# A change to a kernel

A Trainium2 kernel in Tile. Each change is traced through the code before it is run; then its result is given, and at the end why.

## The inputs

The reference program's inputs, by name, type and shape:

~~~text
L0_attn_inputs: float32 [1, 2048, 1024]
L0_attn_conv_w: float32 [3, 1024, 768]
L0_attn_conv_b: float32 [768]
L0_attn_wq: float32 [256, 16, 64]
L0_attn_bq: float32 [16, 64]
L0_attn_wk: float32 [256, 16, 64]
L0_attn_bk: float32 [16, 64]
L0_attn_wv: float32 [256, 16, 64]
L0_attn_bv: float32 [16, 64]
L0_attn_wo: float32 [16, 64, 256]
L0_attn_bo: float32 [256]
L0_attn_proj_w: float32 [256, 1024]
L0_attn_proj_b: float32 [1024]
L0_ffn_weight: float32 [1024, 1024]
L0_ffn_bias: float32 [1024]
L0_ffn_gate_w: float32 [8, 1024]
L0_ffn_in_channel_scale: float32 [8, 1024]
L0_ffn_out_channel_scale: float32 [8, 1024]
~~~

## The kernel

This version passes the check below.

~~~python
from contextlib import ExitStack
import concourse.bass as bass
import concourse.tile as tile
from concourse import mybir
from concourse.bass import ds, ts
from concourse.masks import make_identity
from concourse._compat import with_exitstack
F32 = mybir.dt.float32
F32R = mybir.dt.float32r
DRAM = bass.MemoryType.DRAM
AF = mybir.ActivationFunctionType
ALU = mybir.AluOpType
AX = mybir.AxisListType
PSUM = bass.MemoryType.PSUM
P = 128
NB = 512
EPS = 1e-5
NEG_INF = -1.0e9
@with_exitstack
def kernel_body(
    ctx: ExitStack,
    tc: tile.TileContext,
    x: bass.AP,
    conv_w: bass.AP,
    conv_b: bass.AP,
    wq: bass.AP,
    bq: bass.AP,
    wk: bass.AP,
    bk: bass.AP,
    wv: bass.AP,
    bv: bass.AP,
    wo: bass.AP,
    bo: bass.AP,
    proj_w: bass.AP,
    proj_b: bass.AP,
    weight_t: bass.AP,
    bias: bass.AP,
    gate_t: bass.AP,
    ics: bass.AP,
    ocs: bass.AP,
    out: bass.AP,
):
    nc = tc.nc
    T, D = x.shape
    E = ics.shape[0]
    W, HE = wq.shape
    DH = 64
    NT = T // P
    DC = D // P
    NW = conv_w.shape[0]
    WC = W // P
    NHP = HE // P
    NG = T // NB
    BPG = NB // P
    NH2 = D // NB
    QC = 32
    QSCALE = 1.0 / (DH**0.5)
    def pool(stack, name, bufs, **kw):
        return stack.enter_context(tc.tile_pool(name=name, bufs=bufs, reuse_waits="tile", **kw))
    const = pool(ctx, "const", 1)
    spill = pool(ctx, "spill", 1, space=DRAM)
    small = pool(ctx, "small", 4)
    banks = {n: pool(ctx, f"ps_{n}", 2, space=PSUM) for n in ("mm", "acc", "tr", "sm")}
    def bank(kind, shape, name):
        return banks[kind].tile(shape, F32, name=name, tag=kind)
    fw = pool(ctx, "fw", 1)
    tables = fw.tile([P, NB], F32R, name="tables")
    assert NH2 == 2 and 16 * E == P
    hbias = fw.tile([P, D], F32, name="hbias")
    b1 = ctx.enter_context(ExitStack())
    cwp = pool(b1, "cwp", 6)
    ve = pool(b1, "ve", 1)
    wins = b1.enter_context(ExitStack())
    xwp = pool(wins, "xwp", 2, side="right")
    ring = b1.enter_context(ExitStack())
    sw = pool(ring, "sw1", 1, side="right").tile([P, DC, D], F32R, name="sw")
    xring = pool(ring, "xring", 8, side="right")
    xnp = pool(ring, "xnp", 3, side="right")
    x1 = {}
    def load_x(t):
        x1[t] = xring.tile([P, D], F32, name=f"x1_{t}", tag="x1")
        nc.sync.dma_start(out=x1[t], in_=x[ts(t, P), :])
    def pin(ins):
        tc.keep_in_program_order(ins)
    ident = const.tile([P, P], F32, name="ident")
    make_identity(nc, ident)
    nhalf = const.tile([P, 1], F32, name="nhalf")
    nc.gpsimd.memset(nhalf, -0.5)
    gate_sb = const.tile([P, DC, QC], F32, name="gate_sb")
    nc.gpsimd.memset(gate_sb, 0.0)
    fold = const.tile([P, E], F32, name="fold")
    lower = const.tile([P, 1], F32, name="lower")
    sides = const.tile([P, 1], F32, name="sides")
    def small_constants():
        nc.vector.tensor_copy(fold, ident[:, 0:E])
        for j in range(1, 4):
            nc.vector.tensor_tensor(fold, fold, ident[:, ds(j * QC, E)], ALU.add)
        half = ident.rearrange("p (g h j) -> p g h j", g=4, h=2)[:, :, 1, :]
        nc.vector.tensor_reduce(lower, half, AX.XY, ALU.add)
        nc.vector.tensor_scalar(sides, lower, -2.0, 1.0, ALU.mult, ALU.add)
    def table_loads(tmp):
        raw = tmp[:, 0, 0:NB]
        for n, src in enumerate((ics, ocs)):
            for h in range(NH2):
                nc.gpsimd.dma_start(
                    out=raw[ts(2 * n + h, QC), :],
                    in_=src[:, ts(h, NB)].unsqueeze(0).broadcast_to([4, E, NB]),
                )
        return raw
    def lower_terms(raw):
        nc.vector.tensor_scalar(raw, raw, lower, None, ALU.mult)
    def table_terms(raw, upper):
        nc.vector.scalar_tensor_tensor(tables, upper.bitcast(F32), sides, raw, ALU.mult, ALU.add)
    conv_b_sb = const.tile([P, NW], F32, name="conv_b_sb")
    bq_sb = const.tile([P, NHP], F32, name="bq_sb")
    bk_sb = const.tile([P, NHP], F32, name="bk_sb")
    bv_sb = const.tile([P, NHP], F32, name="bv_sb")
    bo_sb = const.tile([P, WC], F32, name="bo_sb")
    def normalize(dst, src, name, pinned=False, on_vector=False):
        sums_of(dst, src, name, pinned, on_vector)()
    def sums_of(dst, src, name, pinned=False, on_vector=False):
        stats = small.tile([P, NH2, 6], F32, name=f"st_{name}", tag="stats")
        for h in range(NH2):
            ins = nc.vector.bn_stats(out=stats[:, h, :], in_=src[:, ts(h, NB)])
            if pinned:
                pin(ins)
        mv = small.tile([P, 2], F32, name=f"mv_{name}", tag="mv")
        nc.vector.bn_aggr(out=mv, in_=stats)
        rstd = small.tile([P, 1], F32, name=f"rs_{name}", tag="rstd")
        nc.vector.tensor_scalar(rstd, mv[:, 1:2], EPS, None, ALU.add)
        nc.gpsimd.tensor_tensor(rstd, rstd, nhalf, ALU.pow)
        if on_vector:
            def by_vector():
                for h in range(on_vector):
                    cols = ts(h, D // on_vector)
                    nc.vector.tensor_scalar(dst[:, cols], src[:, cols], mv[:, 0:1], rstd, ALU.subtract, ALU.mult)
            return by_vector
        shift = small.tile([P, 1], F32, name=f"sh_{name}", tag="shift")
        nc.gpsimd.tensor_scalar(shift, mv[:, 0:1], rstd, -1.0, ALU.mult, ALU.mult)
        return lambda: nc.scalar.activation(dst, src, AF.Identity, bias=shift, scale=rstd)
    class Ffn:
        def __init__(self, name, sw, work, xnp, first, end, row, ahead, after, between, beside, kept=1, leave=None):
            self.behind = False
            self.kept, self.leave = kept, leave or (lambda t, h: None)
            self.name, self.sw, self.work, self.xnp, self.first, self.end = name, sw, work, xnp, first, end
            self.row, self.ahead, self.after, self.between, self.beside = row, ahead, after, between, beside
            self.xns, self.xnTs, self.lgps, self.routs, self.rTs, self.oscs, self.ys = ({} for _ in range(7))
        def norm(self, t, pinned=False, on_vector=False):
            for n in range(t, min(t + 2, self.end)):
                self.ahead(n)
            self.norm_sums(t, pinned, on_vector)()
        def norm_sums(self, t, pinned=False, on_vector=False):
            self.xns[t] = self.xnp.tile([P, D], F32, name=f"xn_{self.name}_{t}", tag="xn")
            return sums_of(self.xns[t], self.row(t), f"{self.name}_{t}", pinned, on_vector)
        def add_bias(self, t):
            nc.gpsimd.dma_start(out=self.row(t), in_=hbias, accum_op=ALU.add)
        def transpose(self, t, copies=(nc.scalar.copy, nc.scalar.copy)):
            xn = self.xns.pop(t)
            xnT = self.work.tile([P, DC, P], F32, name=f"xnT_{self.name}_{t}", tag="xnT", bufs=3)
            for h, copy in enumerate(copies):
                tr = bank("tr", [P, 4, P], f"tr_{self.name}_{t}_{h}")
                for c in range(4):
                    nc.tensor.transpose(tr[:, c, :], xn[:, ts(4 * h + c, P)], ident)
                copy(xnT[:, 4 * h : 4 * h + 4, :], tr)
            self.xnTs[t] = xnT
        def gate(self, t):
            xnT = self.xnTs[t]
            lgp = bank("sm", [P, P], f"lgp_{self.name}_{t}")
            for c in range(DC):
                nc.tensor.matmul(
                    lgp[ts(c % 4, QC), :],
                    lhsT=gate_sb[:, c, :],
                    rhs=xnT[:, c, :],
                    start=(c < 4),
                    stop=(c >= DC - 4),
                )
            lgs = small.tile([P, P], F32, name=f"lgs_{self.name}_{t}", tag="lgs", bufs=2)
            nc.scalar.copy(lgs, lgp)
            self.lgps[t] = lgs
        def route(self, t, beside=lambda: None):
            lg = bank("sm", [P, E], f"lg_{self.name}_{t}")
            nc.tensor.matmul(lg, lhsT=self.lgps.pop(t), rhs=fold, start=True, stop=True)
            nmax = small.tile([P, 1], F32, name=f"nm_{self.name}_{t}", tag="nmax")
            nc.vector.tensor_reduce(nmax, lg, AX.X, ALU.max, negate=True)
            rout = small.tile([P, E], F32, name=f"ro_{self.name}_{t}", tag="rout")
            rsum = small.tile([P, 1], F32, name=f"rsum_{self.name}_{t}", tag="rsum")
            nc.scalar.activation(rout, lg, AF.Exp, bias=nmax, accum_out=rsum)
            beside()
            nc.vector.reciprocal(rsum, rsum)
            rhl = small.tile([P, 8, 2, E], F32R, name=f"rhl_{self.name}_{t}", tag="rhl")
            copies = rout.unsqueeze(1).broadcast_to([P, 8, E])
            nc.vector.tensor_scalar(rhl[:, :, 0, :], copies, rsum, None, ALU.mult)
            nc.vector.scalar_tensor_tensor(
                rhl[:, :, 1, :], copies, rsum, rhl[:, :, 0, :].bitcast(F32), ALU.mult, ALU.subtract
            )
            self.routs[t] = rhl
        def turn(self, t):
            rt = bank("sm", [P, P], f"rt_{self.name}_{t}")
            nc.tensor.transpose(rt, self.routs.pop(t).bitcast(F32).rearrange("p a b e -> p (a b e)"), ident)
            rT = small.tile([P, P], F32R, name=f"rT_{self.name}_{t}", tag="rT", bufs=2)
            nc.vector.tensor_copy(rT, rt)
            self.rTs[t] = rT
        def scale(self, t, copy=nc.scalar.copy, out=False, lows=(nc.gpsimd, nc.gpsimd)):
            xnT, rT = self.xnTs.pop(t), self.rTs[t]
            yhl = self.work.tile([P, 2, DC, P], F32R, name=f"y_{self.name}_{t}", tag="y")
            scs = [bank("tr", [P, 4, P], f"is_{self.name}_{t}_{h}") for h in range(NH2)]
            for c in range(4):
                for h, sc in enumerate(scs):
                    nc.tensor.matmul(
                        sc[:, c, :],
                        lhsT=tables[ts(h, QC), ts(c, P)],
                        rhs=rT[ts(h, QC), :],
                        start=True,
                        stop=True,
                    )
            if out:
                self.out_scale(t)
            for h, sc in enumerate(scs):
                y = xnT[:, 4 * h : 4 * h + 4, :]
                nc.vector.tensor_tensor(y, y, sc, ALU.mult)
                yh, yl = (yhl[:, n, 4 * h : 4 * h + 4, :] for n in range(2))
                copy(yh, y)
                lows[h].tensor_tensor(yl, y, yh.bitcast(F32), ALU.subtract)
            self.ys[t] = yhl
        def out_scale(self, t):
            rT = self.rTs.pop(t)
            osc = self.work.tile([P, D], F32, name=f"os_{self.name}_{t}", tag="osc")
            pos = [bank("acc", [P, NB], f"po_{self.name}_{t}_{h}") for h in range(NH2)]
            for h, po in enumerate(pos):
                rows = ts(NH2 + h, QC)
                nc.tensor.matmul(po, lhsT=rT[rows, :], rhs=tables[rows, :], start=True, stop=True)
            for h, po in enumerate(pos):
                nc.scalar.mul(osc[:, ts(h, NB)], po, 0.5)
            self.oscs[t] = osc
        def main(self, t, *halves, beside={}, apart=DC):
            y, xrow = self.ys[t], self.row(t)
            pms = {h: bank("mm", [P, NB], f"pm_{self.name}_{t}_{h}") for h in halves}
            for c, h in [(c, h) for c in range(apart) for h in halves] + [
                (c, h) for h in halves for c in range(apart, DC)
            ]:
                if h == halves[0] and c in beside:
                    beside[c]()
                for n in range(2):
                    ins = nc.tensor.matmul(
                        pms[h],
                        lhsT=y[:, n, c, :],
                        rhs=self.sw[:, c, ts(h, NB)],
                        start=(c == 0 and n == 0),
                        stop=(c == DC - 1 and n == 1),
                    )
                    if self.behind:
                        pin(ins)
                        self.behind = False
                if c == DC - 1:
                    o, xt = self.oscs[t][:, ts(h, NB)], xrow[:, ts(h, NB)]
                    nc.vector.tensor_tensor(pms[h], pms[h], o, ALU.mult)
                    nc.vector.tensor_tensor(xt, xt, pms[h], ALU.add)
                    self.leave(t, h)
            if NH2 - 1 in pms:
                del self.ys[t], self.oscs[t]
        def fill(self):
            a = self.first
            return [
                lambda: [(self.norm(t, t > a), self.add_bias(t)) for t in range(a, a + 3)],
                lambda: self.on(self.transpose, a),
                lambda: self.on(self.gate, a),
                lambda: (self.on(self.route, a), self.on(self.transpose, a + 1)),
                lambda: (self.on(self.turn, a), self.on(self.gate, a + 1)),
                lambda: self.scale(a, out=True),
                lambda: (self.on(self.route, a + 1), self.on(self.transpose, a + 2)),
                lambda: (self.on(self.turn, a + 1), self.norm(a + 3, True), self.add_bias(a + 3)),
            ]
        def on(self, stage, t, *more):
            if self.first <= t < self.end:
                stage(t, *more)
        def run(self, first):
            self.behind = first > self.first
            for t in range(first, self.end):
                if t + 2 not in self.lgps:
                    self.on(self.gate, t + 2)
                if t + 1 < self.end:
                    self.scale(t + 1, out=True)
                self.main(t, 0, beside={DC // 2: lambda: self.on(self.route, t + 2)})
                self.on(self.transpose, t + 3)
                self.on(self.between, t - 2)
                self.on(self.norm, t + 4, t < self.kept)
                self.on(self.add_bias, t + 4)
                self.main(t, 1, beside={DC // 2: lambda: self.on(self.turn, t + 2)})
                self.on(self.after, t - 1)
                self.beside(t)
    NK = 8
    SCALES = (1.0, -2.0 / 9, -2.0 / 9, 1.0 / 90, 1.0 / 90, 1.0 / 180, 1.0 / 180, 1.0)
    PAIRS = ((1, 2), (3, 4), (5, 6))
    QT = 3 * P // 6
    NQ = -(-T // 6)
    TRIPLES = -(-NT // 3)
    SIZES = [min(QT, NQ - n * QT) for n in range(TRIPLES)]
    ROW = QT + 1
    LEFT, RIGHT = 5 * ROW - 1, QT
    AT = (LEFT, *(j * ROW for j in range(6)), 1)
    KEPT = (TRIPLES - 2, TRIPLES - 1)
    win_dram = [spill.tile([P, DC, 6 * ROW], F32, name=f"win_{n}") for n in range(KEPT[0])]
    x2, x2ns, xws = {}, {}, {}
    V = {k: ve.tile([P, DC, NQ], F32, name=f"v_{k}", tag=f"v{k}") for k in (0, NK - 1)}
    def next_x(t):
        if t not in x1:
            load_x(t)
    def window(n):
        if n not in xws:
            xws[n] = xwp.tile([P, DC, 6 * ROW], F32, name=f"xw_{n}", tag="xw")
            if SIZES[n] < QT:
                rows6 = xws[n].rearrange("p c (k q) -> p c k q", q=ROW)
                nc.gpsimd.memset(rows6[:, :, :, SIZES[n] - 1 :], 0.0)
            else:
                nc.gpsimd.memset(xws[n][:, :, 2 * ROW - 1 :: ROW], 0.0)
            if n == 0:
                nc.gpsimd.memset(xws[n][:, :, LEFT : LEFT + 1], 0.0)
        return xws[n]
    def norm_x2(t):
        x2_sums(t)()
    def x2_sums(t):
        xn = x2ns[t] = xnp.tile([P, D], F32, name=f"x2n_{t}", tag="xn")
        x2[t] = spill.tile([P, D], F32, name=f"x2_{t}")
        nc.sync.dma_start(out=x2[t], in_=x1[t])
        return sums_of(xn, x1.pop(t), f"x2_{t}", on_vector=2 * (t + 1 == NT))
    def transpose_x2(t):
        xn = x2ns.pop(t)
        n, third = divmod(t, 3)
        xw = window(n)
        at = third * P
        head = -at % 6
        tail = (at + P) % 6
        for h in range(DC // 4):
            tr = bank("acc", [P, 4, P], f"tr2_{t}_{h}")
            for c in range(4):
                nc.tensor.transpose(tr[:, c, :], xn[:, ts(4 * h + c, P)], ident)
            rows6 = xw[:, 4 * h : 4 * h + 4, :].rearrange("p c (k q) -> p c k q", q=ROW)
            q, whole = (at + head) // 6, (P - head - tail) // 6
            copy = nc.scalar.copy
            copy(
                rows6[:, :, :, ds(q, whole)],
                tr[:, :, head : P - tail].rearrange("p c (q k) -> p c k q", k=6),
            )
            if head:
                copy(rows6[:, :, 6 - head : 6, q - 1], tr[:, :, 0:head])
            if tail:
                copy(rows6[:, :, 0:tail, q + whole], tr[:, :, P - tail : P])
        if third == 2 or t + 1 == NT:
            end_transform(n, 0)
        if third == 0 and n > 0:
            nc.gpsimd.tensor_copy(xws[n - 1][:, :, RIGHT : RIGHT + 1], xw[:, :, 0:1])
            if n - 1 not in KEPT:
                store_window(n - 1)
        if t == NT - 3:
            window(TRIPLES - 1)
        if third == 2 and n + 1 < TRIPLES:
            nc.gpsimd.tensor_copy(window(n + 1)[:, :, LEFT : LEFT + 1], xw[:, :, LEFT + QT : LEFT + ROW])
    def tokens(xw, n):
        return [xw[:, :, ds(at, SIZES[n])] for at in AT]
    def columns(k, n):
        return V[k][:, :, ds(n * QT, SIZES[n])]
    def end_transform(n, k, pinned=False):
        d = tokens(xws[n], n)
        a, b, c, e = (d[0], d[2], d[4], d[6]) if k == 0 else (d[7], d[5], d[3], d[1])
        v = columns(k, n)
        kept = pin if pinned else lambda ins: None
        kept(nc.vector.tensor_tensor(v, c, b, ALU.subtract))
        kept(nc.vector.scalar_tensor_tensor(v, v, 5.25, a, ALU.mult, ALU.add))
        kept(nc.vector.tensor_tensor(v, v, e, ALU.subtract))
    def store_window(n):
        end_transform(n, NK - 1)
        nc.sync.dma_start(out=win_dram[n], in_=xws[n])
    def load_window(n, pl):
        xws[n] = pl.tile([P, DC, 6 * ROW], F32, name=f"xl_{n}", tag="xw")
        nc.scalar.dma_start(out=xws[n], in_=win_dram[n])
    VT = 3
    def transform(n, k, tf, into=columns):
        _, d1, d2, d3, d4, d5, d6, _ = tokens(xws[n], n)
        a, b = into(k, n), into(k + 1, n)
        tmp = tf.tile([P, DC, QT], F32, name=f"vt_{n}_{k}", tag="vt", bufs=VT)[:, :, 0 : SIZES[n]]
        f, even, odd, last = {
            1: (-4.25, 1.0, 1.0, 1.0),
            3: (-5.0, 0.25, 4.0, 0.5),
            5: (-1.25, 4.0, 0.25, 2.0),
        }[k]
        nc.vector.scalar_tensor_tensor(a, d4, f, d2, ALU.mult, ALU.add)
        nc.vector.scalar_tensor_tensor(a, a, even, d6, ALU.mult, ALU.add)
        nc.vector.scalar_tensor_tensor(tmp, d3, f, d1, ALU.mult, ALU.add)
        nc.vector.scalar_tensor_tensor(tmp, d5, odd, tmp, ALU.mult, ALU.add)
        nc.vector.scalar_tensor_tensor(b, tmp, -last, a, ALU.mult, ALU.add)
        nc.vector.scalar_tensor_tensor(a, tmp, last, a, ALU.mult, ALU.add)
    WORDER = [*range(2 * WC, NW), *range(2 * WC)]
    def beside(t):
        if t >= NT - 3:
            for i in (2 * (t - NT + 3), 2 * (t - NT + 3) + 1):
                load_g(WORDER[i], 0, pinned=True)
    gs, us, ms = {}, {}, {}
    def load_g(w, *taps, pinned=False):
        for j in taps:
            gs[w, j] = cwp.tile([P, DC, P], F32, name=f"g_{w}_{j}", tag="cw")
            ins = nc.sync.dma_start(out=gs[w, j], in_=conv_w[w, :, j])
            if pinned:
                pin(ins)
    qkv_dram = [spill.tile([P, T], F32, name=f"qkv_{w}") for w in range(NW)]
    def taps_begin(w, ks, up):
        b = up.tile([P, DC, P], F32, name=f"u_{w}_{ks[1]}", tag=f"u{ks[1]}")
        us.setdefault(w, {})[ks[1]] = b
        if ks[0] == 1:
            pin(nc.gpsimd.dma_start(out=b, in_=conv_w[w, :, 0]))
            nc.gpsimd.dma_start(out=b, in_=conv_w[w, :, 2], accum_op=ALU.add)
        else:
            four, one = (2, 0) if ks[0] == 3 else (0, 2)
            nc.scalar.mul(b, gs[w, four], 4.0)
            nc.gpsimd.dma_start(out=b, in_=conv_w[w, :, one], accum_op=ALU.add)
    def taps_end(w, ks, up):
        a = us[w][ks[0]] = up.tile([P, DC, P], F32, name=f"u_{w}_{ks[0]}", tag=f"u{ks[0]}")
        b = us[w][ks[1]]
        f = 1.0 if ks[0] == 1 else 2.0
        pin(nc.vector.scalar_tensor_tensor(a, gs[w, 1], f, b, ALU.mult, ALU.add))
        pin(nc.vector.scalar_tensor_tensor(b, gs[w, 1], -f, b, ALU.mult, ALU.add))
    turns = iter(range(NW * NK))
    accs = {}
    FIRST = 4 * QT
    def product_columns(w, k, uk, lo, hi):
        if (w, k) not in accs:
            accs[w, k] = bank(("mm", "acc")[next(turns) // 2 % 2], [P, NQ], f"cv_{w}_{k}")
        for c in range(DC):
            nc.tensor.matmul(
                accs[w, k][:, lo:hi],
                lhsT=uk[:, c, :],
                rhs=V[k][:, c, lo:hi],
                start=(c == 0),
                stop=(c == DC - 1),
            )
    def product(w, k, uk, mp):
        product_columns(w, k, uk, FIRST if (w, k) in accs else 0, NQ)
        acc = accs.pop((w, k))
        m = ms.setdefault(w, {})
        m[k] = mp.tile([P, NQ], F32, name=f"m_{w}_{k}", tag=f"m{k}", bufs=NW if k in (0, NK - 1) else 1)
        if k == 1:
            nc.scalar.activation(m[k], acc, AF.Identity, bias=conv_b_sb[:, w : w + 1], scale=SCALES[k])
        else:
            nc.scalar.mul(m[k], acc, SCALES[k])
    def conv_ends(mp, tf, up, xs):
        at0 = KEPT[0] * QT
        y6 = mp.tile([P, NQ, 6], F32, name="kept", tag="y6", bufs=1).rearrange("p q j -> p (q j)")
        kept = y6[:, 0 : 2 * DC * (NQ - at0)].rearrange("p (k c q) -> p k c q", k=2, c=DC)
        def aside(k, n):
            return kept[:, k - 5, :, ds(n * QT - at0, SIZES[n])]
        jobs = [
            *((n, k) for n in KEPT for k in (1, 3, 5)),
            *((n, k) for n in range(KEPT[0]) for k in (1, 3)),
        ]
        loads = {(KEPT[0], 5): (1, xwp), (KEPT[1], 5): (2, xwp), (0, 3): (3, xs)}
        load_window(0, xs)
        begun = WORDER[0]
        taps_begin(begun, PAIRS[2], up)
        for at in range(2 * NW):
            last, i = divmod(at, NW)
            w = WORDER[i]
            product(w, last * (NK - 1), gs[w, 2 * last], mp)
            if at == 0:
                for n in KEPT:
                    end_transform(n, NK - 1, True)
            if not last:
                load_g(w, 2)
                if w == begun:
                    taps_begin(w, PAIRS[0], up)
                    taps_begin(w, PAIRS[1], up)
            elif i == 0:
                load_g(w, 1)
            elif i < 4:
                load_g(WORDER[1], (1, 2, 0)[i - 1])
            share = len(jobs) * at // (2 * NW), len(jobs) * (at + 1) // (2 * NW)
            for n, k in jobs[slice(*share)]:
                transform(n, k, tf, aside if k == 5 else columns)
                if (n, k) in loads:
                    load_window(*loads[n, k])
        return kept
    def last_transforms(tf, kept):
        for k in PAIRS[-1]:
            V[k] = ve.tile([P, DC, NQ], F32, name=f"v_{k}", tag=f"v{0 if k == 5 else NK - 1}")
            nc.scalar.copy(V[k][:, :, KEPT[0] * QT :], kept[:, k - 5])
        for n in (1, 2, 3, 0):
            transform(n, 5, tf)
            if n == 1:
                load_window(0, xwp)
    def outputs(w, mp):
        m = ms[w]
        y = mp.tile([P, NQ, 6], F32, name=f"y6_{w}", tag="y6", bufs=1)
        s1, s2, s3 = (mp.tile([P, NQ], F32, name=f"c_{w}_{n}", tag=f"c{n}", bufs=1) for n in range(3))
        d1, d2, d3 = m[2], m[4], m[6]
        add, stt = nc.vector.tensor_tensor, nc.vector.scalar_tensor_tensor
        def both(s, d, k):
            add(s, m[k], m[k + 1], ALU.add)
            add(d, m[k], m[k + 1], ALU.subtract)
        both(s1, d1, 1)
        both(s2, d2, 3)
        add(m[0], m[0], s1, ALU.add)
        add(m[0], m[0], s2, ALU.add)
        add(m[7], m[7], d1, ALU.add)
        stt(m[7], d2, 32.0, m[7], ALU.mult, ALU.add)
        r1, r3 = m[1], m[3]
        stt(r1, d2, 2.0, d1, ALU.mult, ALU.add)
        stt(r3, s2, 4.0, s1, ALU.mult, ALU.add)
        stt(d1, d2, 8.0, d1, ALU.mult, ALU.add)
        stt(s1, s2, 16.0, s1, ALU.mult, ALU.add)
        both(s3, d3, 5)
        for j, (c, f, r) in enumerate(
            ((s3, 32.0, m[0]), (d3, 16.0, r1), (s3, 8.0, r3), (d3, 4.0, d1), (s3, 2.0, s1), (d3, 1.0, m[7]))
        ):
            stt(y[:, :, j], c, f, r, ALU.mult, ALU.add)
        nc.sync.dma_start(out=qkv_dram[w], in_=y.rearrange("p q j -> p (q j)")[:, 0:T])
    def begin(ffn, work):
        raws = {}
        def load_raw(c):
            pl, tag = (cwp, "cw") if c < 6 else (xring, "x1")
            raws[c] = pl.tile([P, D], F32, name=f"raw_{c}", tag=tag)
            nc.sync.dma_start(out=raws[c], in_=weight_t[ts(c, P), :])
        def sign(*chunks):
            for c in chunks:
                nc.scalar.activation(sw[:, c, :], raws[c], AF.Sign)
        tmp = work.tile([P, 2, D], F32, name="tables_raw", tag="y")
        upper = work.tile([P, 2, D], F32R, name="tables_upper", tag="y")[:, 0, 0:NB]
        rows = work.tile([P, D], F32, name="gate_rows", tag="osc")[0:DC, :]
        nc.scalar.dma_start(out=rows, in_=gate_t.rearrange("(c p) e -> c (p e)", p=P))
        load_x(0)
        load_x(1)
        for c in range(DC):
            load_raw(c)
            if c == 5:
                nc.sync.dma_start(out=hbias, in_=bias.broadcast_to([P, D]))
        load_x(2)
        load_x(3)
        load_x(4)
        load_x(5)
        raw = table_loads(tmp)
        small_constants()
        gt = bank("sm", [P, E, DC], "gt")
        for e in range(E):
            nc.tensor.transpose(gt[:, e, :], rows.rearrange("c (p e) -> c e p", e=E)[:, e, :], ident[0:DC, 0:DC])
        nc.scalar.copy(gate_sb[:, :, 0:E], gt.rearrange("p e c -> p c e"))
        on_vector = (nc.vector.tensor_copy,) * 2
        ffn.norm_sums(0, on_vector=2)()
        norm = ffn.norm_sums(1, on_vector=1)
        ffn.transpose(0)
        norm()
        sign(0)
        ffn.gate(0)
        ffn.route(0, lambda: (nc.scalar.copy(upper, raw), lower_terms(raw)))
        ffn.transpose(1)
        table_terms(raw, upper)
        ffn.turn(0)
        sign(1)
        ffn.scale(0, lows=(nc.vector, nc.gpsimd))
        ffn.gate(1)
        sign(2)
        nc.scalar.mul(hbias, hbias, 0.5)
        ffn.add_bias(0)
        norms = {}
        def part(*steps):
            def run():
                for stage, *a in steps:
                    stage(*a)
            return run
        def sums(t, on_vector=False):
            norms[t] = ffn.norm_sums(t, on_vector=on_vector)
        def apply(t):
            norms.pop(t)()
        beside = {
            1: part((sign, 3)),
            2: part((sums, 2, 1), (ffn.route, 1), (sign, 4)),
            3: part((sign, 5), (apply, 2)),
            4: part((ffn.turn, 1), (sign, 6, 7), (ffn.transpose, 2, on_vector)),
            5: part((ffn.scale, 1), (ffn.add_bias, 1), (sums, 3, 1)),
            6: part((ffn.out_scale, 0), (ffn.gate, 2)),
        }
        ffn.main(0, 0, 1, beside=beside, apart=DC - 2)
        apply(3)
        ffn.out_scale(1)
        ffn.add_bias(2)
        rest = []
        ffn.main(1, 0, beside={
            2: part((ffn.route, 2), (sums, 4)),
            4: part((ffn.transpose, 3), (apply, 4), (ffn.add_bias, 4)),
            6: part((ffn.turn, 2)),
        })
        ffn.gate(3)
        ffn.scale(2, out=True)
        ffn.add_bias(3)
        ffn.main(1, 1, beside={
            1: lambda: rest.append(x2_sums(0)),
            3: part((ffn.route, 3), (ffn.transpose, 4)),
            5: part((sums, 5)),
            6: part((ffn.turn, 3)),
        })
        ffn.gate(4)
        rest[0]()
        apply(5)
        ffn.add_bias(5)
    with ExitStack() as ph:
        work = pool(ph, "work1", 2, side="right")
        ffn = Ffn("f1", sw, work, xnp, 0, NT, lambda t: x1[t], next_x, norm_x2, transpose_x2, beside)
        with tc.manual_schedule():
            begin(ffn, work)
        for dst, src in ((conv_b_sb, conv_b), (bq_sb, bq), (bk_sb, bk), (bv_sb, bv), (bo_sb, bo)):
            tc.keep_in_program_order(nc.sync.dma_start(out=dst, in_=src))
        ffn.run(2)
    norm_x2(NT - 1)
    transpose_x2(NT - 2)
    product_columns(WORDER[0], 0, gs[WORDER[0], 0], 0, FIRST)
    transpose_x2(NT - 1)
    product_columns(WORDER[1], 0, gs[WORDER[1], 0], 0, FIRST)
    ring.close()
    up = pool(b1, "up", 1)
    vm = pool(b1, "vm", 1)
    mp = pool(b1, "mp", 1)
    for k in range(1, 5):
        V[k] = vm.tile([P, DC, NQ], F32, name=f"v_{k}", tag=f"v{k}")
    xs = pool(wins, "xs", 1, side="right")
    tf = pool(wins, "tf", 1, side="right")
    kept = conv_ends(mp, tf, up, xs)
    for ks in PAIRS[:2]:
        taps_end(WORDER[0], ks, up)
    b2 = ctx.enter_context(ExitStack())
    qkvs = {}
    def load_qkv(g, pl):
        qkvs[g] = [pl.tile([P, WC, NB], F32, name=f"qkv_{g}_{n}", tag=f"qkv{n}") for n in range(3)]
        for w in WORDER:
            n, c = divmod(w, WC)
            nc.sync.dma_start(out=qkvs[g][n][:, c, :], in_=qkv_dram[w][:, ts(g, NB)])
    def load_rows(pl, w_dram, name, n):
        w_sb = pl.tile([P, w_dram.shape[0] // P, n], F32, name=name)
        pin(nc.sync.dma_start(out=w_sb, in_=w_dram.rearrange("(c p) n -> p c n", p=P)))
        return w_sb
    for i, w in enumerate(WORDER):
        for ks in PAIRS:
            for k in ks:
                product(w, k, us[w][k], mp)
            if i == 0 and ks[0] == 1:
                last_transforms(tf, kept)
                wins.close()
                taps_end(w, PAIRS[-1], up)
            if ks[0] == 1 and i + 2 < NW:
                load_g(WORDER[i + 2], 1, 2, 0)
            if i + 1 < NW:
                taps_begin(WORDER[i + 1], ks, up)
            if ks is PAIRS[-1]:
                outputs(w, mp)
            if i + 1 < NW:
                taps_end(WORDER[i + 1], ks, up)
        if i == 1:
            aw = pool(b2, "aw", 1, side="right")
            qkv0 = pool(b2, "qkv0", 1, side="right")
            wv_sb, wq_sb, wk_sb = (load_rows(aw, a, n, HE) for a, n in ((wv, "wv_sb"), (wq, "wq_sb"), (wk, "wk_sb")))
    load_qkv(0, qkv0)
    b1.close()
    b3 = ctx.enter_context(ExitStack())
    sw2 = pool(b3, "sw2", 1).tile([P, DC, D], F32R, name="sw2")
    f2 = ctx.enter_context(ExitStack())
    rring = pool(b3, "rring", 8)
    rows, x3 = {}, {}
    def load_rows2(t):
        if t in rows:
            return
        rows[t] = rring.tile([P, D], F32, name=f"xf_{t}", tag="x")
        nc.sync.dma_start(out=rows[t], in_=x3[t])
    def store(t):
        nc.sync.dma_start(out=out[ts(t, P), :], in_=rows.pop(t))
    def leave(t, h):
        if t + 1 == NT:
            nc.sync.dma_start(out=out[ts(t, P), ts(h, NB)], in_=rows[t][:, ts(h, NB)])
    with ExitStack() as ph:
        ow = pool(ph, "ow", 1)
        ap2 = pool(ph, "ap2", 2)
        ap4 = pool(ph, "ap4", 4)
        qkv1 = pool(b2, "qkv1", 1, side="right")
        load_qkv(1, qkv1)
        wo_sb, pw_sb = load_rows(ow, wo, "wo_sb", W), load_rows(ow, proj_w, "pw_sb", D)
        projb_sb = ow.tile([P, D], F32, name="projb_sb")
        pin(nc.sync.dma_start(out=projb_sb, in_=proj_b.broadcast_to([P, D])))
        PPV = NB // P
        steps = [(g, hp) for g in range(NG) for hp in range(NHP)]
        vhs, qks, prs, pTs, oTs, accs = {}, {}, {}, {}, {}, {}
        def stage_qkv(g, hp):
            if hp == 0 and g > 0 and g + 1 < NG:
                load_qkv(g + 1, (qkv0, qkv1)[(g + 1) % 2])
            if g == 2:
                raw = rring.tile([P, D], F32, name=f"raw2_{hp}", tag="x")
                nc.sync.dma_start(out=raw, in_=weight_t[ts(hp, P), :])
                nc.scalar.activation(sw2[:, hp, :], raw, AF.Sign)
            if hp == 1:
                for t in range(g * BPG, (g + 1) * BPG):
                    rows[t] = rring.tile([P, D], F32, name=f"xr_{t}", tag="x")
                    pin(nc.sync.dma_start(out=rows[t], in_=x2[t]))
            if 3 <= hp < 3 + BPG:
                xt = rows[g * BPG + hp - 3]
                pin(nc.gpsimd.tensor_tensor(xt, xt, projb_sb, ALU.add))
            for half in (0, 1) if (g, hp) == (0, 0) else (hp // PPV,) if hp % PPV == 0 and (g, hp) != (0, PPV) else ():
                vh = ap2.tile([P, BPG, NB], F32, name=f"vh_{g}_{half}", tag="vh")
                for b in range(BPG):
                    pv = bank("mm", [P, NB], f"pv_{g}_{half}_{b}")
                    for c in range(WC):
                        nc.tensor.matmul(
                            pv,
                            lhsT=qkvs[g][2][:, c, ts(b, P)],
                            rhs=wv_sb[:, c, ts(half, NB)],
                            start=(c == 0),
                            stop=(c == WC - 1),
                        )
                    if b % 2 == 0 or g == 0:
                        nc.scalar.copy(vh[:, b, :], pv)
                    else:
                        nc.vector.tensor_copy(vh[:, b, :], pv)
                vhs[g, half] = vh
            got = []
            for n, w_sb in enumerate((wq_sb, wk_sb)):
                pq = bank("mm", [P, NB], f"pq_{g}_{hp}_{n}")
                for c in range(WC):
                    nc.tensor.matmul(
                        pq,
                        lhsT=w_sb[:, c, ts(hp, P)],
                        rhs=qkvs[g][n][:, c, :],
                        start=(c == 0),
                        stop=(c == WC - 1),
                    )
                h = ap2.tile([P, NB], F32, name=f"qk_{g}_{hp}_{n}", tag=f"qk{n}")
                if n == 0:
                    nc.vector.tensor_scalar(h, pq, bq_sb[:, hp : hp + 1], QSCALE, ALU.add, ALU.mult)
                else:
                    nc.vector.tensor_scalar(h, pq, bk_sb[:, hp : hp + 1], None, ALU.add)
                got.append(h)
            qks[g, hp] = got
        def stage_softmax(g, hp):
            qh, kh = qks.pop((g, hp))
            sc = [bank("tr", [P, BPG, P], f"sc_{g}_{hp}_{j}") for j in range(2)]
            for b in range(BPG):
                for j in range(2):
                    nc.tensor.matmul(
                        sc[j][:, b, :],
                        lhsT=qh[ts(j, DH), ts(b, P)],
                        rhs=kh[ts(j, DH), ts(b, P)],
                        start=True,
                        stop=True,
                    )
            prs[g, hp] = []
            for j in range(2):
                p = ap4.tile([P, BPG, P], F32, name=f"p_{g}_{hp}_{j}", tag="p")
                nc.scalar.copy(p, sc[j])
                nc.gpsimd.affine_select(
                    out=p,
                    in_=p,
                    pattern=[[0, BPG], [-1, P]],
                    compare_op=ALU.is_ge,
                    fill=NEG_INF,
                    base=0,
                    channel_multiplier=1,
                )
                nmax = small.tile([P, BPG], F32, name=f"anm_{g}_{hp}_{j}", tag="anmax")
                nc.vector.tensor_reduce(nmax, p, AX.X, ALU.max, negate=True)
                asum = small.tile([P, BPG], F32, name=f"asum_{g}_{hp}_{j}", tag="asum")
                for b in range(BPG):
                    nc.scalar.activation(
                        p[:, b, :],
                        p[:, b, :],
                        AF.Exp,
                        bias=nmax[:, b : b + 1],
                        accum_out=asum[:, b : b + 1],
                    )
                nc.vector.reciprocal(asum, asum)
                nc.vector.tensor_tensor(p, p, asum.unsqueeze(2).broadcast_to([P, BPG, P]), ALU.mult)
                prs[g, hp].append(p)
        def stage_transpose(g, hp):
            pTs[g, hp] = []
            for j, p in enumerate(prs.pop((g, hp))):
                pt = bank("sm", [P, BPG, P], f"pt_{g}_{hp}_{j}")
                for b in range(BPG):
                    nc.tensor.transpose(pt[:, b, :], p[:, b, :], ident)
                pT = ap4.tile([P, BPG, P], F32, name=f"pT_{g}_{hp}_{j}", tag="pT")
                if j == 0:
                    nc.scalar.copy(pT, pt)
                else:
                    nc.vector.tensor_copy(pT, pt)
                pTs[g, hp].append(pT)
        def stage_values(g, hp):
            pT, vh = pTs.pop((g, hp)), vhs[g, hp // PPV]
            po = bank("sm", [P, BPG, P], f"ao_{g}_{hp}")
            for b in range(BPG):
                for j in range(2):
                    nc.tensor.matmul(
                        po[ts(j, DH), b, :],
                        lhsT=vh[:, b, ds((hp % PPV) * P + j * DH, DH)],
                        rhs=pT[j][:, b, :],
                        start=True,
                        stop=True,
                    )
            oT = ap2.tile([P, BPG, P], F32, name=f"oT_{g}_{hp}", tag="oT")
            nc.vector.tensor_scalar(oT, po, bv_sb[:, hp : hp + 1], None, ALU.add)
            oTs[g, hp] = oT
        def stage_wo(g, hp):
            oT = oTs.pop((g, hp)).rearrange("p b q -> p (b q)")
            if hp == 0:
                accs[g] = [bank("acc", [P, NB], f"acc_{g}_{m}") for m in range(WC)]
            for m in range(WC):
                nc.tensor.matmul(
                    accs[g][m],
                    lhsT=wo_sb[:, hp, ts(m, P)],
                    rhs=oT,
                    start=(hp == 0),
                    stop=(hp == NHP - 1),
                )
            if hp == NHP - 1:
                o2T = ap2.tile([P, WC, NB], F32, name=f"o2T_{g}", tag="o2T", bufs=1)
                for m in range(WC):
                    nc.scalar.activation(o2T[:, m, :], accs[g][m], AF.Identity, bias=bo_sb[:, m : m + 1])
                accs[g] = o2T
        def stage_proj(g):
            o2T = accs.pop(g)
            for b in range(BPG):
                for h in range(NH2):
                    pp = bank("mm", [P, NB], f"pp_{g}_{b}_{h}")
                    for m in range(WC):
                        nc.tensor.matmul(
                            pp,
                            lhsT=o2T[:, m, ts(b, P)],
                            rhs=pw_sb[:, m, ts(h, NB)],
                            start=(m == 0),
                            stop=(m == WC - 1),
                        )
                    xt = rows[g * BPG + b][:, ts(h, NB)]
                    nc.vector.tensor_tensor(xt, pp, xt, ALU.add)
                t = g * BPG + b
                x3[t] = spill.tile([P, D], F32, name=f"x3_{t}")
                nc.sync.dma_start(out=x3[t], in_=rows.pop(t))
        stages = (stage_qkv, stage_softmax, stage_transpose, stage_values, stage_wo)
        ended, parts = None, []
        for i in range(len(steps) + len(stages)):
            for n, stage in enumerate(stages):
                if 0 <= i - n < len(steps):
                    stage(*steps[i - n])
                if n == 0 and i == len(steps) - 1:
                    b2.close()
                    work = pool(f2, "work2", 2, side="right")
                    ffn = Ffn("f2", sw2, work, pool(f2, "xn2", 3, side="right"), 0, NT, lambda t: rows[t], load_rows2, store, lambda t: None, lambda t: None, NT, leave)
                    parts = ffn.fill()
                if n == 1 and ended is not None:
                    stage_proj(ended)
                    ended = None
                if n in (1, 3) and i >= len(steps) and parts:
                    parts.pop(0)()
            last = i - (len(stages) - 1)
            if 0 <= last < len(steps) and steps[last][1] == NHP - 1:
                ended = steps[last][0]
    for part in parts:
        part()
    ffn.run(0)
    f2.close()
    b3.close()
def kernel(**inputs):
    import numpy as _np
    import concourse.bacc as _bacc
    import concourse.tile as _tile
    from concourse import mybir as _mybir
    from concourse.bass_utils import run_bass_kernel_spmd as _run
    i = {
        n.replace("L0_attn_", "").replace("L0_ffn_", ""): _np.asarray(v) for n, v in inputs.items()
    }
    def columns(b):
        return b.reshape(-1, P).T
    d, w3 = i["conv_w"].shape[1:]
    w = i["wq"].shape[0]
    laid = {
        "x": i["inputs"].reshape(-1, d),
        "conv_w": i["conv_w"].reshape(3, d // P, P, w3 // P, P).transpose(3, 2, 0, 1, 4),
        "conv_b": columns(i["conv_b"]),
        "wq": i["wq"].reshape(w, -1),
        "bq": columns(i["bq"]),
        "wk": i["wk"].reshape(w, -1),
        "bk": columns(i["bk"]),
        "wv": i["wv"].reshape(w, -1),
        "bv": columns(i["bv"]),
        "wo": i["wo"].reshape(-1, w),
        "bo": columns(i["bo"]),
        "proj_w": i["proj_w"],
        "proj_b": i["proj_b"].reshape(1, d),
        "weight_t": i["weight"].T,
        "bias": i["bias"].reshape(1, d),
        "gate_t": i["gate_w"].T,
        "ics": i["in_channel_scale"],
        "ocs": i["out_channel_scale"],
    }
    nc = _bacc.Bacc("TRN2", target_bir_lowering=False, num_devices=1)
    arrays, args = {}, []
    for name, a in laid.items():
        a = _np.ascontiguousarray(a)
        arrays[f"in_{name}_dram"] = a
        args.append(
            nc.dram_tensor(f"in_{name}_dram", a.shape, _mybir.dt.from_np(a.dtype), kind="ExternalInput").ap()
        )
    args.append(nc.dram_tensor("out_0_dram", laid["x"].shape, _mybir.dt.float32, kind="ExternalOutput").ap())
    with _tile.TileContext(nc) as tc:
        kernel_body(tc, *args)
    r = _run(nc, [arrays], core_ids=[0])
    return r.results[0]["out_0_dram"].reshape(i["inputs"].shape)
~~~

## The check

Each version is built for the chip and then run in the instruction-level simulator with its race detector on. The run must end, and the outputs must be finite and agree with the reference within bounds. A version can fail by a data race, a semaphore race, a deadlock, NaN or inf, wrong values, a read of memory that it has not written, or a refusal by the build. The simulator fills memory that was never written with NaN and refuses most reads of bytes that still belong to an earlier tile. Tile gives a tile its slot at its first write; tiles of one tag take their slots in the order in which the code first writes them, while other ready work may be reordered; a deadlock over slots is found when the kernel is built.

## Change 1, to the kernel above

~~~diff
--- before.py
+++ after.py
@@ -107,10 +107,14 @@
                     in_=src[:, ts(h, NB)].unsqueeze(0).broadcast_to([4, E, NB]),
                 )
         return raw
-    def lower_terms(raw):
-        nc.vector.tensor_scalar(raw, raw, lower, None, ALU.mult)
-    def table_terms(raw, upper):
-        nc.vector.scalar_tensor_tensor(tables, upper.bitcast(F32), sides, raw, ALU.mult, ALU.add)
+    def upper_terms(raw, upper, n):
+        nc.scalar.copy(upper[ts(n, P // 2), :], raw[ts(n, P // 2), :])
+    def table_terms(raw, upper, n):
+        at = ts(n, P // 2)
+        nc.vector.tensor_scalar(raw[at, :], raw[at, :], lower[at, :], None, ALU.mult)
+        nc.vector.scalar_tensor_tensor(
+            tables[at, :], upper[at, :].bitcast(F32), sides[at, :], raw[at, :], ALU.mult, ALU.add
+        )
     conv_b_sb = const.tile([P, NW], F32, name="conv_b_sb")
     bq_sb = const.tile([P, NHP], F32, name="bq_sb")
     bk_sb = const.tile([P, NHP], F32, name="bk_sb")
@@ -545,14 +549,17 @@
         norm = ffn.norm_sums(1, on_vector=1)
         ffn.transpose(0)
         norm()
+        upper_terms(raw, upper, 0)
+        table_terms(raw, upper, 0)
         sign(0)
         ffn.gate(0)
-        ffn.route(0, lambda: (nc.scalar.copy(upper, raw), lower_terms(raw)))
+        ffn.route(0)
         ffn.transpose(1)
-        table_terms(raw, upper)
         ffn.turn(0)
         sign(1)
         ffn.scale(0, lows=(nc.vector, nc.gpsimd))
+        upper_terms(raw, upper, 1)
+        table_terms(raw, upper, 1)
         ffn.gate(1)
         sign(2)
         nc.scalar.mul(hbias, hbias, 0.5)
~~~

### Trace

1. Inventory, in diff order.
 - Hunk 1: `lower_terms` goes. `upper_terms(raw, upper, n)` copies 64 partitions on ScalarE. `table_terms(raw, upper, n)` multiplies `raw` in place and writes `tables`, both on VectorE over the same 64 partitions. Buffers: `raw` (tile `tmp`, tag "y" of `work1`), `upper` (tag "y" of `work1`), `tables`, `lower`, `sides`. No PSUM.
 - Hunk 2a: the n=0 calls go after `norm()` and before `sign(0)`.
 - Hunk 2b: `ffn.route(0)` loses its `beside` callback, and the old `table_terms(raw, upper)` after `ffn.transpose(1)` goes.
 - Hunk 2c: the n=1 calls go after `ffn.scale(0, lows=(nc.vector, nc.gpsimd))`.

2. Row mapping. `table_loads` writes `raw[ts(2 * n + h, QC), :]` with QC = 32. `ics` fills rows 0..31 and 32..63; `ocs` fills rows 64..95 and 96..127. With `ts(n, P // 2)`, n=0 is rows 0..63 (ics) and n=1 is rows 64..127 (ocs). The halves match the two tables exactly, and together they cover all 128 rows.

3. Are the sliced operands legal? Every operand of one instruction starts at the same partition: 0 for n=0, 64 for n=1, including `lower[at, :]` and `sides[at, :]`. The Trainium skill's page "VectorE: DVE Perf Modes" warns about two SBUF inputs of one Vector instruction in different quadrants; in `scalar_tensor_tensor` here `upper`, `sides` and `raw` all start in one quadrant. `upper[at, :].bitcast(F32)` keeps a 4-byte element. The writer of `upper` is still a ScalarE copy into F32R. Nothing illegal appears here.

4. Is the arithmetic order kept within a half? The copy `upper[...] <- raw[...]` comes first, then `raw * lower` in place, then `tables = upper*sides + raw`. This is the old sequence, restricted to rows. The write of `raw` after the copy's read crosses from ScalarE to VectorE; Tile tracks that dependency by tile access history. `lower` and `sides` are written in `small_constants()`, called before both places.

5. Do readers of `tables` see written rows? `scale` reads `tables[ts(h, QC), ts(c, P)]` with h = 0, 1, so rows 0..63, produced by n=0 before `scale(0)`. `out_scale` reads `ts(NH2 + h, QC)`, so rows 64..127. `scale(0, ...)` has `out=False`; the first `out_scale(0)` is in `beside[6]` of `ffn.main(0, ...)`, after the n=1 calls. By data alone, the split is sound.

6. Does removing the `beside` of `route(0)` break anything? Its default is `lambda: None`, so `beside()` is an empty call. `rout` and `rsum` are untouched. This closes.

7. Slots of tag "y": are the longer lives of `tmp` and `upper` affordable? The pool is `work = pool(ph, "work1", 2, side="right")`, so tag "y" has 2 slots. The users in `begin` are:
 - `tmp = work.tile([P, 2, D], F32, name="tables_raw", tag="y")`, first written by the GpSimd DMAs of `table_loads`: slot 0.
 - `upper`, from `work.tile([P, 2, D], F32R, name="tables_upper", tag="y")`, first written by `upper_terms(raw, upper, 0)`: slot 1.
 - `yhl = self.work.tile([P, 2, DC, P], F32R, ..., tag="y")` in `scale`, with no `bufs` override; `self.work` is this same `work`. For t = 0 it is the third tile of the tag.
 All three are 2*1024*4 = 8192 bytes per partition, and the third one needs a released slot.

8. When is a slot released? A tile's release depends on all its accessors. Before the change, the last accessor of both `tmp` and `upper` was `table_terms(raw, upper)`, written before `ffn.turn(0)` and `ffn.scale(0)`; thus both slots were free for `y_f1_0` and then `y_f1_1`. After the change the last accessors are:
 - `tmp`: `upper_terms(raw, upper, 1)` (read) and `table_terms(raw, upper, 1)` (read and write), both after `scale(0)`.
 - `upper`: the write by `upper_terms(..., 1)` and the read by `table_terms(..., 1)`, both after `scale(0)`.
 So at the first write of `y_f1_0` neither slot is released.

9. What writes `y_f1_0` first, and on which queue? In `scale(0)`, for h = 0: `nc.vector.tensor_tensor(y, y, sc, ALU.mult)` works on `xnT` and may run. Then `copy(yh, y)`, with `copy=nc.scalar.copy`, is the first write of `yhl` and must wait for a slot. Next comes `lows[0]`, VectorE, writing `yl` of the same tile and reading `yh`; then h = 1 with `lows[1]` on GpSimd. Following in the code: `nc.scalar.copy(upper[64:128], raw[64:128])` on ScalarE, then two VectorE instructions on rows 64..127.

10. Could the later instructions overtake? `begin(ffn, work)` runs inside `with tc.manual_schedule():`, whose name and hand-interleaved body indicate that the written order is the issue order. The builder's code for it is not printed. The Trainium skill's PSUM page states that the ScalarE and VectorE queues are strict FIFO, so nothing passes at run time either. On ScalarE, `copy(yh, y)` stands in front of `upper_terms(..., 1)`. On VectorE, the `yl` subtraction of h = 0 stands in front of `table_terms(..., 1)`. The cycle is: `copy(yh, y)` waits for the release of `tmp` or `upper`; the release waits for the n=1 instructions; those wait behind `copy(yh, y)` on ScalarE, and behind the `yl` subtraction that needs it on VectorE.

11. Could a different slot help? No third slot exists: `bufs` is 2, and `xnT` (with its own `bufs=3`), `osc` and `rT` have other tags. The two tiles are not views of one tile; they are separate `work.tile` calls. `gate_rows` under tag "osc" is unaffected, since it is last read by the `gt` transposes well before `out_scale(0)`.

12. Remaining place: the early n=0 calls in front of `sign(0)` on ScalarE. They wait on the GpSimd DMAs into `raw`, issued in `table_loads` before any `norm_sums`. Those DMAs need only the external `ics` and `ocs`. This can delay the engine but forms no cycle.

13. Weighing. The row split is correct by data and operand rules, which makes the change look safe. The fault is the lifetime of the two setup tiles: three live tiles on two slots of tag "y", with the releasing instructions written after the blocked write on the same in-order engines. Under the written order it is certain, and it is a slot deadlock found at build. The only escape would be a scheduler hoisting the n=1 instructions over the blocked copy, which a manual schedule speaks against. The forecast is a deadlock.

Verdict before the run: it deadlocks (chance of passing: 5 in 100).

### Result

The version deadlocked.

~~~text
DeadlockException: Deadlock detected!
Tile xw_2_1444 (needed by I-1445, InstMemset from kernel.py::319) is waiting for a slot of tag 'xw' of pool 'xwp' (bufs=2); all of that tag's slots are held by xw_0_687, xw_1_999.
Tile y_f1_0_264 (needed by I-276, InstTensorCopy from kernel.py::226) is waiting for a slot of tag 'y' of pool 'work1' (bufs=2); all of that tag's slots are held by tables_raw_133, tables_upper_134.
Tile x1_6_704 (needed by I-705, InstDMACopy from kernel.py::82) is waiting for a slot of tag 'x1' of pool 'xring' (bufs=8); all of that tag's slots are held by raw_6_154, raw_7_156, x1_0_137, x1_1_139, x1_2_158, x1_3_160, x1_4_162, x1_5_164.
If the tiles on a line above must be live at the same time, raise bufs= for their tag or give some of them another tag.
  line 908, in kernel: with _tile.TileContext(nc) as tc:
~~~

## Trying a fix

Steps 7 to 10 found it: y_f1_0_264, needed by I-276, waits on tag 'y' (bufs=2), held by tables_raw_133 and tables_upper_134 until the n=1 calls behind scale(0). The xw_2_1444 and x1_6_704 lines are likely consequences of that stall.

~~~diff
--- before.py
+++ after.py
@@ -526,5 +526,5 @@
                 nc.scalar.activation(sw[:, c, :], raws[c], AF.Sign)
         tmp = work.tile([P, 2, D], F32, name="tables_raw", tag="y")
-        upper = work.tile([P, 2, D], F32R, name="tables_upper", tag="y")[:, 0, 0:NB]
+        upper = work.tile([P, D], F32R, name="tables_upper", tag="osc")[:, 0:NB]
         rows = work.tile([P, D], F32, name="gate_rows", tag="osc")[0:DC, :]
         nc.scalar.dma_start(out=rows, in_=gate_t.rearrange("(c p) e -> c (p e)", p=P))
~~~

Tag "y" then holds only tables_raw, so y_f1_0 takes its second slot; y_f1_1 comes in beside[5], after the n=1 calls. Tag "osc" holds gate_rows and tables_upper, both finished before out_scale(0) in beside[6]. The new tile is 4096 bytes per partition, the tag's present size, so space does not grow. The remaining risk is a later fault that the deadlock hid, such as a refused half-partition operand; it looks small. Chance of passing: 90 in 100.

The patched version passed the check.

The pass confirms that moving tables_upper to tag "osc" clears the deadlock and that the lines for `xw` and `x1` went with it; the patched version was not run on a chip. The patch cures the fault and keeps both halves of the change where it put them. It gives up one "osc" slot to tables_upper until the n=1 calls have finished.

## Why change 1 failed

The deciding rule is that tiles of one tag share its slots, and where all of them are held, a tile's first write waits until an earlier tile is released after its last accessor. Where a manual schedule keeps the written order, a release written behind that waiting write on the same in-order queue cannot come. Before the change, `table_terms(raw, upper)` stood before `ffn.turn(0)` and `ffn.scale(0, ...)`, so both setup tiles were released first.

On a chip. The build stops while the instructions are being ordered, so no program exists and nothing reaches a chip.

The trace in hindsight. The forecast was right, and steps 7 to 10 decided it. Step 10 relied on `manual_schedule`, whose code is not printed, and inferred from its name and the hand-interleaved body that the written order holds. The deadlock agrees with that inference and leaves no sign of the hoisting that step 13 kept open. The trace did not foresee the message's lines for the tags "xw" and "x1", which were gone once the slot cycle was cured.

To carry over. When a change moves the last use of a tile later under a hand-written order, count the live tiles of its tag at each first write of that tag which the use now follows, and check that a slot can be released there without an instruction that must itself wait for that write.
